# Linear cross-attention followed by a routed low-rank expert mix

A Trainium2 kernel in raw Bass, and a series of changes to it. Each change is traced through the code, then its result is given.

The kernel runs two phases over 32 batches: `attention`, which writes `o_dram`, and `expert_mix`, which reads it back and writes `out`. In each phase every engine issues its own list of calls per step, and the stages of one batch are spread over neighbouring steps, in `attention` by the offsets in `DELAY`. Products are formed from high and low parts in `split_products`. In `attention` the 18 PSUM jobs of `RING` share three slots of two banks beside the accumulator `acc`, and many SBUF operands have two halves picked by batch parity. Nearly all ordering comes from counted semaphores: an instruction increments one on completion, and consumers wait for a count worked out from the batch and group index.

## The inputs

The reference program's inputs, by name, type and shape:

~~~text
x: float32 [32, 128, 1024]
ctx_4096: float32 [32, 128, 1024]
L0_xattn_Wq: float32 [512, 128]
L0_xattn_Wkv: float32 [1024, 128]
L0_xattn_Wout: float32 [128, 512]
L0_xattn_b_out: float32 [128]
L0_xattn_g: float32 [1, 128, 1]
L0_ffn_A: float32 [64, 16, 1024]
L0_ffn_B: float32 [64, 1024, 16]
L0_ffn_Wr: float32 [64, 1024]
~~~

## The kernel

This version passes the check below. Parts that the changes do not touch are left out, as marked.

~~~python
from contextlib import ExitStack
import concourse.bass as bass
from concourse import mybir
F32 = mybir.dt.float32
F32R = mybir.dt.float32r
ALU = mybir.AluOpType
ACT = mybir.ActivationFunctionType
X = mybir.AxisListType.X
P = 128
BANK = 512
BATCHES, N = 32, 1024
HEADS, DH = 8, 64
HD = HEADS * DH
CH = HD // P
NCH = N // P
EXPERTS, RANK, TOPK = 64, 16, 16
KR = EXPERTS * RANK
KCH = KR // P
EPS = 1e-5
MIX_SCALE = 32.0 / RANK
LOWEST = -3.4028234e38
def wait_for(eng, sem, value):
    if isinstance(value, int) and value <= 0:
        return
    eng.wait_ge(sem, value)
def per_row(col, groups, width):
    return col.unsqueeze(2).broadcast_to([col.shape[0], groups, width])
def split_products(pe, out, stat_hi, stat_lo, mov_hi, mov_lo, first, last):
    pe.matmul(out, stat_hi, mov_hi, start=first, stop=False)
    pe.matmul(out, stat_hi, mov_lo, start=False, stop=False)
    return pe.matmul(out, stat_lo, mov_hi, start=False, stop=last)
def attention_weights(nc, ident, ps, w, Wq, Wkv, Wout, b_out, g):
    with ExitStack() as ctx:
        def sb(name, shape, dt=F32):
            return ctx.enter_context(nc.sbuf_tensor(name, shape, dt))
        def sem(name):
            return ctx.enter_context(nc.semaphore(name))
# ... lines 38 to 60 left out
        def _(sp):
            for dst, src in ((wq_raw[:, :, :], Wq.rearrange("(j p) c -> p j c", p=P)),
# ... lines 63 to 67 left out
                             (w["g"][:, :], g.rearrange("a c b -> (a c) b"))):
                sp.dma_start(dst, src).then_inc(weights_loaded, 16)
        @block.gpsimd
        def _(pool):
            pool.memset(w["minus_half"][:, :], -0.5)
            pool.memset(w["one"][:, :], 1.0)
            pool.memset(ident[:, :], 0.0).then_inc(ident_zeroed, 1)
            pool.wait_ge(ident_zeroed, 1)
            pool.affine_select(out=ident[:, :], in_=ident[:, :], compare_op=ALU.not_equal, fill=1.0,
                               base=0, pattern=[[-1, P]], channel_multiplier=1).then_inc(ident_ready, 1)
# ... lines 78 to 123 left out
RING = ["KT0", "Q0", "KT1", "K0", "KT2", "Q1", "KT3", "K1", "Q2",
        "QT0", "K2", "M0", "QT1", "Q3", "QT2", "K3", "QT3", "C0"]
SLOTS = 3
DELAY = {"X": -1, "K": 0, "C": 0, "Q": 0, "KT": 1, "M": 1, "QT": 1, "O": 2}
PER_BATCH = {"K": 4, "C": 1, "Q": 4, "KT": 4, "M": 1, "QT": 4}
FIRST_STEP, FULL_FROM, FULL_TO, STEPS = -1, 4, BATCHES - 2, BATCHES + 2
def attention(nc, ident, ps, w, x, context, o_dram):
    with ExitStack() as ctx:
        def sb(name, shape, dt=F32):
            return ctx.enter_context(nc.sbuf_tensor(name, shape, dt))
        def sem(name):
            return ctx.enter_context(nc.semaphore(name))
# ... lines 136 to 191 left out
        def slot(job):
            return ps[:, RING.index(job) % SLOTS]
        def flat(job):
            return slot(job).rearrange("p a b -> p (a b)")
        acc = ps[:, SLOTS]
        acc_flat = acc.rearrange("p a b -> p (a b)")
        def on(kind, s, edge):
            return not edge or 0 <= s - DELAY[kind] < BATCHES
# ... lines 200 to 220 left out
        STAGES = ("X", "K", "Q", "C", "KT", "M", "QT", "O")
        block = ctx.enter_context(nc.Block())
        @block.sync
        def _(sp):
            def load_context(b, p):
                wait_for(sp, ctx_lo_ready, b - 1)
                wait_for(sp, c_turned, b - 1)
                sp.dma_start(ctx_sb[:, p, :], context[b]).then_inc(ctx_loaded[p], 16)
            def load_x(b, p):
                wait_for(sp, xn_ready, b - 1)
                sp.dma_start(x_sb[:, p, :], x[b]).then_inc(x_loaded[p], 16)
            def step(s, par, edge):
                if not edge or 0 <= s + 1 < BATCHES:
                    load_context(s + 1, 1 - par)
                if not edge or 0 <= s + 2 < BATCHES:
                    load_x(s + 2, par)
                if on("O", s, edge):
                    sp.wait_ge(o_copied, s - 2 + 1)
                    sp.dma_start(o_dram[s - 2], o_sb[:, par, :]).then_inc(o_stored[par], 16)
# ... lines 240 to 244 left out
        def _(pool):
            def rstd_x(b):
                pool.wait_ge(veps_ready, b + 1)
                wait_for(pool, xn_ready, b)
                pool.tensor_tensor(rstd[:, :], veps[:, :], w["minus_half"][:, :], ALU.pow).then_inc(rstd_ready, 1)
            def context_hi(b, p):
                pool.wait_ge(ctx_loaded[p], 8 * (b - p) + 16)
                wait_for(pool, k_made, CH * (b - 1))
                pool.tensor_tensor(ctx_hi[:, p, :], ctx_sb[:, p, :], w["one"][:, 0:1].broadcast_to([P, N]),
                                   ALU.mult).then_inc(ctx_hi_ready, 1)
            def context_lo(b, p):
                pool.wait_ge(ctx_hi_ready, b + 1)
                pool.tensor_tensor(ctx_lo[:, p, :], ctx_sb[:, p, :], ctx_hi[:, p, :].bitcast(F32),
                                   ALU.subtract).then_inc(ctx_lo_ready, 1)
            def x_lo(b, p):
                wait_for(pool, q_made, 4 * (b - 1))
                pool.wait_ge(xn_hi_ready, b + 1)
                pool.tensor_tensor(xn_lo[:, p, :], xn[:, :], xn_hi[:, p, :].bitcast(F32),
                                   ALU.subtract).then_inc(xn_lo_ready, 1)
            def norm_queries(b, p, i):
                pool.wait_ge(q_inv_ready, 4 * b + i + 1)
                v = eq[:, p, 2 * i:2 * i + 2, :].rearrange("p n (h d) -> p (n h) d", d=DH)
                pool.tensor_tensor(v, v, per_row(q_inv[:, i, :], 2 * HEADS, DH), ALU.mult).then_inc(q_normed, 1)
            def keys_lo(b, i):
                pool.wait_ge(kT_hi_ready, 4 * b + i + 1)
                pool.tensor_tensor(kT_lo[:, i % 2, :, :], kT[:, i % 2, :, :], kT_hi[:, i % 2, :, :].bitcast(F32),
                                   ALU.subtract).then_inc(kT_lo_ready, 1)
            def step(s, par, edge):
                X_, K, Q, C, KT, M, QT, O = (on(k, s, edge) for k in STAGES)
                if KT:
                    keys_lo(s - 1, 0)
                if KT:
                    norm_queries(s - 1, 1 - par, 3)
                if KT:
                    keys_lo(s - 1, 1)
                    keys_lo(s - 1, 2)
                    keys_lo(s - 1, 3)
                if X_:
                    rstd_x(s + 1)
                if Q:
                    norm_queries(s, par, 0)
                    norm_queries(s, par, 1)
                if X_:
                    context_hi(s + 1, 1 - par)
                    context_lo(s + 1, 1 - par)
                    x_lo(s + 1, 1 - par)
                if Q:
                    norm_queries(s, par, 2)
            each_step(pool, step)
        @block.scalar
        def _(act):
            def keys_copy(b, i):
                act.wait_ge(kT_turned, 4 * b + i + 1)
                wait_for(act, kT_lo_ready, 4 * b + i - 1)
                act.copy(kT[:, i % 2, :, :], slot(f"KT{i}")).then_inc(kT_copied, 1)
            def keys_hi(b, i):
                act.wait_ge(kT_copied, 4 * b + i + 1)
                wait_for(act, t_part, 4 * b + i - 1)
                act.copy(kT_hi[:, i % 2, :, :], kT[:, i % 2, :, :]).then_inc(kT_hi_ready, 1)
            def query_hi(b, j):
                act.wait_ge(q_turned, 4 * b + j + 1)
                wait_for(act, o_part, 4 * b + j - 1)
                act.copy(q_hi[:, j % 2, :], flat(f"QT{j}")).then_inc(q_hi_ready, 1)
            def exp_queries(b, p, i):
                act.wait_ge(q_shifted, 4 * b + i + 1)
                v = eq[:, p, 2 * i:2 * i + 2, :]
                act.activation(v, v, ACT.Exp).then_inc(q_exp, 1)
            def exp_keys(b, p, i):
                act.wait_ge(k_min_ready, 4 * b + i + 1)
                act.activation(ek[:, p, i, :], flat(f"K{i}"), ACT.Exp, bias=k_min[:, p, i:i + 1], scale=-1.0,
                               accum_out=k_sum[:, p, i:i + 1]).then_inc(k_exp, 1)
            def output(b, p):
                act.wait_ge(o_part, 4 * b + 4)
                if not isinstance(b, int) or b >= 2:
                    act.wait_ge(o_stored[p], 8 * (b - p))
                act.activation(o_sb[:, p, :], acc_flat, ACT.Identity, bias=w["bias"][:, 0:1],
                               scale=1.0).then_inc(o_copied, 1)
            def weighted_hi(b):
                act.wait_ge(t_part, 4 * b + 4)
                wait_for(act, m_made, b)
                act.copy(t_hi[:, :], acc[:, 0]).then_inc(t_hi_ready, 1)
            def folded_hi(b):
                act.wait_ge(m_scaled, 2 * b + 2)
                wait_for(act, o_part, 4 * b)
                act.copy(m_hi[:, :, :], m_full[:, :, :]).then_inc(m_hi_ready, 1)
            def norm_x(b, p):
                act.wait_ge(shift_ready, b + 1)
                wait_for(act, xn_lo_ready, b)
                act.activation(xn[:, :], x_sb[:, p, :], ACT.Identity, bias=shift[:, 0:1],
                               scale=rstd[:, 0:1]).then_inc(xn_ready, 1)
            def x_hi(b, p):
                act.wait_ge(xn_ready, b + 1)
                wait_for(act, q_made, 4 * (b - 1))
                act.copy(xn_hi[:, p, :], xn[:, :]).then_inc(xn_hi_ready, 1)
            def context_turned_hi(b):
                act.wait_ge(c_turned, b + 1)
                wait_for(act, t_part, 4 * b)
                act.copy(cT_hi[:, :, :].rearrange("p a b -> p (a b)"), flat("C0")).then_inc(cT_hi_ready, 1)
            def step(s, par, edge):
                X_, K, Q, C, KT, M, QT, O = (on(k, s, edge) for k in STAGES)
                if KT:
                    keys_copy(s - 1, 0)
                    keys_hi(s - 1, 0)
                if O:
                    output(s - 2, par)
                if KT:
                    keys_copy(s - 1, 1)
                if Q:
                    exp_queries(s, par, 0)
                if KT:
                    keys_hi(s - 1, 1)
                    keys_copy(s - 1, 2)
                if K:
                    exp_keys(s, par, 0)
                if KT:
                    keys_hi(s - 1, 2)
                    keys_copy(s - 1, 3)
                if Q:
                    exp_queries(s, par, 1)
                if KT:
                    keys_hi(s - 1, 3)
                if K:
                    exp_keys(s, par, 1)
                if QT:
                    query_hi(s - 1, 0)
                if KT:
                    weighted_hi(s - 1)
                if Q:
                    exp_queries(s, par, 2)
                if K:
                    exp_keys(s, par, 2)
                if M:
                    folded_hi(s - 1)
                if X_:
                    norm_x(s + 1, 1 - par)
                if QT:
                    query_hi(s - 1, 1)
                if X_:
                    x_hi(s + 1, 1 - par)
                if QT:
                    query_hi(s - 1, 2)
                if Q:
                    exp_queries(s, par, 3)
                if QT:
                    query_hi(s - 1, 3)
                if K:
                    exp_keys(s, par, 3)
                if C:
                    context_turned_hi(s)
            each_step(act, step)
        @block.vector
        def _(dve):
            def query_lo(b, j):
                dve.wait_ge(q_hi_ready, 4 * b + j + 1)
                dve.tensor_tensor(q_lo[:, j % 2, :], flat(f"QT{j}"), q_hi[:, j % 2, :].bitcast(F32),
                                  ALU.subtract).then_inc(q_lo_ready, 1)
            def shift_queries(b, p, i):
                dve.wait_ge(q_made, 4 * b + i + 1)
                src = flat(f"Q{i}").rearrange("p (g d) -> p g d", d=DH)
                dve.tensor_reduce(q_max[:, i, :], src, X, ALU.max).then_inc(q_max_ready, 1)
                dve.wait_ge(q_max_ready, 4 * b + i + 1)
                dst = eq[:, p, 2 * i:2 * i + 2, :].rearrange("p n (h d) -> p (n h) d", d=DH)
                dve.tensor_tensor(dst, src, per_row(q_max[:, i, :], 2 * HEADS, DH),
                                  ALU.subtract).then_inc(q_shifted, 1)
            def sum_queries(b, p, i):
                dve.wait_ge(q_exp, 4 * b + i + 1)
                v = eq[:, p, 2 * i:2 * i + 2, :].rearrange("p n (h d) -> p (n h) d", d=DH)
                dve.tensor_reduce(q_sum[:, i, :], v, X, ALU.add).then_inc(q_summed, 1)
                dve.wait_ge(q_summed, 4 * b + i + 1)
                wait_for(dve, q_normed, 4 * b + i - 3)
                dve.reciprocal(q_inv[:, i, :], q_sum[:, i, :]).then_inc(q_inv_ready, 1)
            def min_keys(b, p, i):
                dve.wait_ge(k_made, 4 * b + i + 1)
                dve.tensor_reduce(k_min[:, p, i:i + 1], flat(f"K{i}"), X, ALU.min).then_inc(k_min_ready, 1)
            def stats_x(b, p):
                dve.wait_ge(x_loaded[p], 8 * (b - p) + 16)
                for h in range(2):
                    dve.bn_stats(stats[:, h, :], x_sb[:, p, h * BANK:(h + 1) * BANK]).then_inc(x_stats, 1)
                dve.drain()
                dve.bn_aggr(mv[:, :], stats[:, :, :]).then_inc(x_mean_ready, 1)
                dve.wait_ge(x_mean_ready, b + 1)
                wait_for(dve, rstd_ready, b)
                dve.tensor_scalar(veps[:, :], mv[:, 1:2], EPS, None, ALU.add).then_inc(veps_ready, 1)
            def shift_x(b):
                dve.wait_ge(rstd_ready, b + 1)
                wait_for(dve, xn_ready, b)
                dve.scalar_tensor_tensor(out=shift[:, :], in0=mv[:, 0:1], scalar=-1.0, in1=rstd[:, :],
                                         op0=ALU.mult, op1=ALU.mult).then_inc(shift_ready, 1)
            def scale_m(b, p):
                dve.wait_ge(k_exp, 4 * b + 4)
                dve.reciprocal(k_inv[:, :], k_sum[:, p, :]).then_inc(k_inv_ready, 1)
                dve.wait_ge(k_inv_ready, b + 1)
                dve.wait_ge(m_made, b + 1)
                wait_for(dve, m_lo_ready, b)
                made = flat("M0").rearrange("p (j h c) -> p j h c", j=CH, h=2)
                for h in range(2):
                    r = slice(h * DH, (h + 1) * DH)
                    dve.scalar_tensor_tensor(out=m_full[r, :, :], in0=made[r, :, h, :], scalar=DH ** -0.5,
                                             in1=per_row(k_inv[r, :], CH, P), op0=ALU.mult,
                                             op1=ALU.mult).then_inc(m_scaled, 1)
            def weighted_lo(b):
                dve.wait_ge(t_hi_ready, b + 1)
                dve.tensor_tensor(t_lo[:, :], acc[:, 0], t_hi[:, :].bitcast(F32), ALU.subtract).then_inc(t_lo_ready, 1)
            def folded_lo(b):
                dve.wait_ge(m_hi_ready, b + 1)
                dve.tensor_tensor(m_lo[:, :, :], m_full[:, :, :], m_hi[:, :, :].bitcast(F32),
                                  ALU.subtract).then_inc(m_lo_ready, 1)
            def context_turned_lo(b):
                dve.wait_ge(cT_hi_ready, b + 1)
                dve.tensor_tensor(cT_lo[:, :, :].rearrange("p a b -> p (a b)"), flat("C0"),
                                  cT_hi[:, :, :].rearrange("p a b -> p (a b)").bitcast(F32),
                                  ALU.subtract).then_inc(cT_lo_ready, 1)
            def step(s, par, edge):
                X_, K, Q, C, KT, M, QT, O = (on(k, s, edge) for k in STAGES)
                if Q:
                    shift_queries(s, par, 0)
                if KT:
                    sum_queries(s - 1, 1 - par, 3)
                if K:
                    min_keys(s, par, 0)
                if Q:
                    shift_queries(s, par, 1)
                    sum_queries(s, par, 0)
                if K:
                    min_keys(s, par, 1)
                if X_:
                    stats_x(s + 1, 1 - par)
                if Q:
                    shift_queries(s, par, 2)
                if QT:
                    query_lo(s - 1, 0)
                if KT:
                    weighted_lo(s - 1)
                if K:
                    min_keys(s, par, 2)
                if M:
                    scale_m(s - 1, 1 - par)
                if X_:
                    shift_x(s + 1)
                if Q:
                    sum_queries(s, par, 1)
                if M:
                    folded_lo(s - 1)
                if QT:
                    query_lo(s - 1, 1)
                if Q:
                    shift_queries(s, par, 3)
                if QT:
                    query_lo(s - 1, 2)
                if K:
                    min_keys(s, par, 3)
                if QT:
                    query_lo(s - 1, 3)
                if Q:
                    sum_queries(s, par, 2)
                if C:
                    context_turned_lo(s)
            each_step(dve, step)
        @block.tensor
        def _(pe):
            def keys(s, par, i, edge):
# ... lines 506 to 509 left out
                for n in range(2):
                    c = slice(n * BANK, (n + 1) * BANK)
                    last = split_products(pe, out[:, n], w["k_hi"][:, i * P:(i + 1) * P], w["k_lo"][:, i * P:(i + 1) * P],
                                          ctx_hi[:, par, c], ctx_lo[:, par, c], True, True)
# ... lines 514 to 524 left out
            def turn_query(s, par, j, edge):
                wait_slot(pe, f"QT{j}", s, edge)
                pe.wait_ge(q_normed, 4 * (s - 1) + 4)
                out = flat(f"QT{j}")
# ... lines 529 to 531 left out
            def turn_keys(s, par, i, edge):
                wait_slot(pe, f"KT{i}", s, edge)
                pe.wait_ge(k_exp, 4 * (s - 1) + 4)
                out = slot(f"KT{i}")
# ... lines 536 to 575 left out
            def step(s, par, edge):
                X_, K, Q, C, KT, M, QT, O = (on(k, s, edge) for k in STAGES)
                if KT:
                    turn_keys(s, par, 0, edge)
                if Q:
                    queries(s, par, 0, edge)
                if O:
                    add_output(s - 2, 3)
                if KT:
                    turn_keys(s, par, 1, edge)
                if K:
                    keys(s, par, 0, edge)
                if KT:
                    turn_keys(s, par, 2, edge)
                if Q:
                    queries(s, par, 1, edge)
                if KT:
                    add_weighted(s - 1, 0)
                    turn_keys(s, par, 3, edge)
                if K:
                    keys(s, par, 1, edge)
                if KT:
                    add_weighted(s - 1, 1)
                if Q:
                    queries(s, par, 2, edge)
                if KT:
                    add_weighted(s - 1, 2)
                if QT:
                    turn_query(s, par, 0, edge)
                if KT:
                    add_weighted(s - 1, 3)
                if K:
                    keys(s, par, 2, edge)
                if M:
                    fold(s, edge)
                if QT:
                    turn_query(s, par, 1, edge)
                if Q:
                    queries(s, par, 3, edge)
                if QT:
                    turn_query(s, par, 2, edge)
                    add_output(s - 1, 0)
                if K:
                    keys(s, par, 3, edge)
                if QT:
                    add_output(s - 1, 1)
                    turn_query(s, par, 3, edge)
                if C:
                    turn_context(s, par, edge)
                if QT:
                    add_output(s - 1, 2)
            each_step(pe, step)
GROUPS = ((0, EXPERTS + 2 * P), (EXPERTS + 2 * P, EXPERTS + 5 * P), (EXPERTS + 5 * P, EXPERTS + 8 * P))
A_JOBS = 1 + KCH
WEIGHT_JOBS = A_JOBS + KCH
def expert_mix(nc, ident, ps, w, x, o_dram, A, B, Wr, out):
    with ExitStack() as ctx:
        def sb(name, shape, dt=F32):
            return ctx.enter_context(nc.sbuf_tensor(name, shape, dt))
        def sem(name):
            return ctx.enter_context(nc.semaphore(name))
# ... lines 637 to 668 left out
        RAW = len(raw)
# ... lines 670 to 684 left out
        OT = YT = XT = ps[:, 0]
        HT = ps[:, 1, 0]
        H = [ps[:, 2, 0], ps[:, 2, 1], ps[:, 1, 1]]
        R = ps[:, 3]
        flat = "p a b -> p (a b)"
        def weight_slot(n):
            pair = ((2, 3, 1) if n < A_JOBS else (3, 0, 1))[n % 3]
            width = EXPERTS if n == 0 else P
            return ps[:, pair].rearrange("p a (b c) -> p (a b) c", c=P)[:, :, 0:width]
        def weight_part(i, n):
            if n == 0:
                return ra[i][:, :, 0:EXPERTS]
            if n < A_JOBS:
                return ra[i][:, :, EXPERTS + (n - 1) * P:EXPERTS + n * P]
            return wb[i][:, n - A_JOBS, :].rearrange("q (p j) -> q j p", j=NCH)
        def weight_jobs(t, place):
            return {(-1, "o"): range(0, 4), (-1, "y"): range(4, 7), (-1, "x"): range(7, A_JOBS),
                    (0, "scores"): range(A_JOBS, WEIGHT_JOBS)}.get((t, place), ()) if isinstance(t, int) else ()
        def order_rows(eng, op, m):
            n = A_JOBS + m
            eng.wait_ge(raw_loaded[n % RAW], 16 * (n // RAW + 1))
            if m >= 2:
                eng.wait_ge(w_turned, n - 2 + 1)
            op(b_rows[:, m % 2, :, :].rearrange("p j (k r) -> p k j r", k=8),
               raw[n % RAW].rearrange("p (k j r) -> p k j r", k=8, j=NCH)).then_inc(b_ordered[m % 2], 1)
        def each_step(eng, step):
            for t in (-1, 0, 1, 2):
# ... lines 712 to 719 left out
        def _(sp):
            def load(b, p):
                wait_for(sp, o_turned, b - 1)
                sp.dma_start(o_sb[:, p, :], o_dram[b]).then_inc(o_loaded[p], 16)
                wait_for(sp, x2_ready, b - 1)
                sp.dma_start(x_sb[:, p, :], x[b]).then_inc(x_loaded[p], 16)
            def load_weights():
                a_v = A.rearrange("k r d -> (k r) d")
                for n in range(WEIGHT_JOBS):
# ... lines 729 to 738 left out
                    else:
                        m = n - A_JOBS
                        dst = raw[n % RAW].rearrange("p (k m) -> p k m", k=8)
                        src = B[m * 8:(m + 1) * 8].rearrange("k (p j) r -> p k (j r)", j=NCH)
                    sp.dma_start(dst, src).then_inc(raw_loaded[n % RAW], 16)
                for i in range(2):
                    sp.wait_ge(b_ordered[i], KCH // 2)
            def step(t, par, mix, ahead, rest_):
                if ahead and (not isinstance(t, int) or t + 2 < BATCHES):
                    load(t + 2, par)
                if rest_:
                    sp.wait_ge(added, t)
                    sp.dma_start(out[t - 1], out_sb[:, :]).then_inc(stored, 16)
            load(0, 0)
# ... lines 753 to 762 left out
        def _(pool):
            def step(t, par, mix, ahead, rest_):
                if ahead:
                    b = t + 1
                    pool.wait_ge(var_ready, b + 1)
                    wait_for(pool, y_ready, b)
                    pool.tensor_tensor(rstd_c[:, :], var_c[:, :], w["minus_half"][:, 0:1].broadcast_to([P, NCH]),
                                       ALU.pow).then_inc(rstd_c_ready, 1)
                    pool.wait_ge(veps_ready, b + 1)
                    wait_for(pool, xn_ready, b)
                    pool.tensor_tensor(rstd[:, :], veps[:, :], w["minus_half"][:, :], ALU.pow).then_inc(rstd_ready, 1)
            each_step(pool, step)
        @block.scalar
        def _(act):
            def weights(t, place):
                for n in weight_jobs(t, place):
                    m = n - A_JOBS
                    if m >= 0 and m % 2 == 0 and m + 2 < KCH:
                        order_rows(act, act.copy, m + 2)
                    act.wait_ge(w_turned, n + 1)
                    act.copy(weight_part(0, n), weight_slot(n)).then_inc(w_hi_ready, 1)
            def turned_hidden(t, half):
                act.wait_ge(h_turned, 2 * t + half + 1)
                wait_for(act, r_made, t)
                dst = hT_hi[:, half * 4:half * 4 + 4, :].rearrange(flat)
                act.copy(dst, HT).then_inc(h_hi_ready, 1)
            def step(t, par, mix, ahead, rest_):
                b = t + 1
                if isinstance(t, int) and t == 0:
                    order_rows(act, act.copy, 0)
                weights(t, "scores")
                if mix:
                    act.wait_ge(neg_top_ready, t + 1)
                    wait_for(act, gate_step, 3 * t)
                    act.activation(e_all[:, :], score[:, :], ACT.Exp, bias=neg_top[:, 0:1],
                                   scale=1.0).then_inc(e_all_ready, 1)
                if ahead:
                    act.wait_ge(o_turned, b + 1)
                    wait_for(act, x_turned, b)
                    act.activation(work[:, :], OT.rearrange(flat), ACT.Square).then_inc(squared, 1)
                if mix:
                    act.wait_ge(top_step, 2 * t + 2)
                    wait_for(act, gate_step, 3 * t)
                    act.activation(e_rest[:, :], rest[:, 1, :], ACT.Exp, bias=neg_top[:, 0:1],
                                   scale=1.0).then_inc(e_rest_ready, 1)
                weights(t, "o")
                if ahead:
                    act.wait_ge(shift_ready, b + 1)
                    act.wait_ge(y_turned, b + 1)
                    act.activation(work[:, :], x2[:, 1 - par, :], ACT.Identity, bias=shift[:, 0:1],
                                   scale=rstd[:, 0:1]).then_inc(xn_ready, 1)
                weights(t, "y")
                if mix:
                    turned_hidden(t, 0)
                if ahead:
                    act.wait_ge(x_turned, b + 1)
                    wait_for(act, h_made, 3 * b)
                    act.copy(xT_hi[:, :, :].rearrange(flat), XT.rearrange(flat)).then_inc(x_hi_ready, 1)
                weights(t, "x")
                if mix:
                    turned_hidden(t, 1)
            each_step(act, step)
        @block.vector
        def _(dve):
            def weights(t, place):
                for n in weight_jobs(t, place):
                    m = n - A_JOBS
                    if m >= 0 and m % 2 == 1 and m + 2 < KCH:
                        order_rows(dve, dve.tensor_copy, m + 2)
                    dve.wait_ge(w_hi_ready, n + 1)
                    dve.tensor_tensor(weight_part(1, n), weight_slot(n), weight_part(0, n).bitcast(F32),
                                      ALU.subtract).then_inc(w_lo_ready, 1)
            def gate_hidden(t, g):
                dve.wait_ge(h_made, 3 * t + g + 1)
                if g == 0:
                    dve.wait_ge(gates_ready, t + 1)
                wait_for(dve, h_turned, 2 * t - 1 if g == 0 else 2 * t)
                lo, hi = (max(c - EXPERTS, 0) for c in GROUPS[g])
                k0, k1 = lo // RANK, hi // RANK
                c0 = EXPERTS if g == 0 else 0
                dve.tensor_tensor(hg[:, lo:hi].rearrange("p (k r) -> p k r", r=RANK),
                                  H[g][:, c0:c0 + hi - lo].rearrange("p (k r) -> p k r", r=RANK),
                                  per_row(gate[:, k0:k1], k1 - k0, RANK), ALU.mult).then_inc(h_gated, 1)
            def turned_hidden(t, half):
                dve.wait_ge(h_hi_ready, 2 * t + half + 1)
                c = slice(half * 4, half * 4 + 4)
                dve.tensor_tensor(hT_lo[:, c, :].rearrange(flat), HT, hT_hi[:, c, :].rearrange(flat).bitcast(F32),
                                  ALU.subtract).then_inc(h_lo_ready, 1)
            def top_scores(t):
                dve.wait_ge(h_made, 3 * t + 1)
                wait_for(dve, e_all_ready, t)
                dve.tensor_copy(score[:, :], H[0][:, 0:EXPERTS]).then_inc(scores_copied, 1)
                dve.drain()
                dve.max(top[:, 0, :], score[:, :]).then_inc(top_step, 1)
                dve.wait_ge(top_step, 2 * t + 1)
                wait_for(dve, e_rest_ready, t)
                dve.tensor_scalar(neg_top[:, :], top[:, 0, 0:1], -1.0, None, ALU.mult).then_inc(neg_top_ready, 1)
                dve.match_replace(rest[:, 0, :], top[:, 0, :], score[:, :], LOWEST)
                dve.drain()
                dve.max(top[:, 1, :], rest[:, 0, :])
                dve.drain()
                dve.match_replace(rest[:, 1, :], top[:, 1, :], rest[:, 0, :], LOWEST).then_inc(top_step, 1)
# ... lines 865 to 868 left out
                dve.wait_ge(gate_step, 3 * t + 1)
                dve.tensor_reduce(gate_sum[:, :], gate_raw[:, :], X, ALU.add).then_inc(gate_step, 1)
                dve.wait_ge(gate_step, 3 * t + 2)
                dve.reciprocal(gate_inv[:, :], gate_sum[:, :]).then_inc(gate_step, 1)
                dve.wait_ge(gate_step, 3 * t + 3)
                dve.tensor_scalar(gate[:, :], gate_raw[:, :], gate_inv[:, 0:1], MIX_SCALE, ALU.mult,
                                  ALU.mult).then_inc(gates_ready, 1)
            def step(t, par, mix, ahead, rest_):
                b, p = t + 1, 1 - par
                if isinstance(t, int) and t == 0:
                    order_rows(dve, dve.tensor_copy, 1)
                weights(t, "scores")
                if mix:
                    top_scores(t)
                if ahead:
                    dve.wait_ge(squared, b + 1)
                    dve.tensor_reduce(var_c[:, :], work[:, :].rearrange("p (n c) -> p n c", c=P), X,
                                      ALU.add).then_inc(var_sum, 1)
                    dve.wait_ge(var_sum, b + 1)
                    dve.tensor_scalar(var_c[:, :], var_c[:, :], 1.0 / P, EPS, ALU.mult, ALU.add).then_inc(var_ready, 1)
                if mix:
                    gates(t)
                if ahead:
                    dve.wait_ge(rstd_c_ready, b + 1)
                    dve.tensor_tensor(work[:, :].rearrange("p (n c) -> p n c", c=P),
                                      OT.rearrange("p a (b c) -> p (a b) c", c=P), per_row(rstd_c[:, :], NCH, P),
                                      ALU.mult).then_inc(y_ready, 1)
                if mix:
                    gate_hidden(t, 0)
                weights(t, "o")
                if rest_:
                    dve.wait_ge(r_made, t)
                    wait_for(dve, stored, 16 * (t - 1))
                    dve.tensor_tensor(out_sb[:, :], R.rearrange(flat), x2[:, 1 - par, :], ALU.add).then_inc(added, 1)
                if ahead:
                    dve.wait_ge(y_turned, b + 1)
                    dve.wait_ge(x_loaded[p], 8 * (b - p) + 16)
                    wait_for(dve, xn_ready, b - 1)
                    wait_for(dve, added, b - 1)
                    dve.scalar_tensor_tensor(out=x2[:, p, :], in0=YT.rearrange(flat), scalar=w["g"][:, 0:1],
                                             in1=x_sb[:, p, :], op0=ALU.mult, op1=ALU.add).then_inc(x2_ready, 1)
                    dve.wait_ge(x2_ready, b + 1)
                    for h in range(2):
                        dve.bn_stats(stats[:, h, :], x2[:, p, h * BANK:(h + 1) * BANK]).then_inc(x2_stats, 1)
                    dve.drain()
                    dve.bn_aggr(mv[:, :], stats[:, :, :]).then_inc(x2_mean, 1)
                    dve.wait_ge(x2_mean, b + 1)
                    dve.tensor_scalar(veps[:, :], mv[:, 1:2], EPS, None, ALU.add).then_inc(veps_ready, 1)
                    dve.wait_ge(rstd_ready, b + 1)
                    dve.scalar_tensor_tensor(out=shift[:, :], in0=mv[:, 0:1], scalar=-1.0, in1=rstd[:, :],
                                             op0=ALU.mult, op1=ALU.mult).then_inc(shift_ready, 1)
                weights(t, "y")
                if mix:
                    gate_hidden(t, 1)
                    turned_hidden(t, 0)
                    gate_hidden(t, 2)
                if ahead:
                    dve.wait_ge(x_hi_ready, b + 1)
                    dve.tensor_tensor(xT_lo[:, :, :].rearrange(flat), XT.rearrange(flat),
                                      xT_hi[:, :, :].rearrange(flat).bitcast(F32), ALU.subtract).then_inc(x_lo_ready, 1)
                weights(t, "x")
                if mix:
                    turned_hidden(t, 1)
            each_step(dve, step)
        @block.tensor
        def _(pe):
            def turn(dst, src, done):
                for n in range(src.shape[1] // P):
                    last = pe.transpose(dst[:, n * P:(n + 1) * P], src[:, n * P:(n + 1) * P], ident[:, :])
                last.then_inc(done, 1)
            def weights(t, place):
                for n in weight_jobs(t, place):
                    m = n - A_JOBS
                    if m >= 0:
                        pe.wait_ge(b_ordered[m % 2], m // 2 + 1)
                    else:
                        pe.wait_ge(raw_loaded[n % RAW], 16 * (n // RAW + 1))
                    if n >= 3:
                        pe.wait_ge(w_lo_ready, n - 2)
                    rows = slice(0, EXPERTS if n == 0 else P)
                    for j in range(NCH):
                        src = b_rows[:, m % 2, j, :] if m >= 0 else raw[n % RAW][rows, j * P:(j + 1) * P]
                        last = pe.transpose(weight_slot(n)[:, j, :], src, ident[rows, rows])
                    last.then_inc(w_turned, 1)
            def hidden(g, chunks):
                c0, c1 = GROUPS[g]
                for n in chunks:
                    last = split_products(pe, H[g][:, 0:c1 - c0], xT_hi[:, n, :], xT_lo[:, n, :],
                                          ra_hi[:, n, c0:c1], ra_lo[:, n, c0:c1], n == 0, n == NCH - 1)
                return last
            def result(chunks):
                for q in chunks:
                    for d in range(2):
                        last = split_products(pe, R[:, d], hT_hi[:, q, :], hT_lo[:, q, :],
                                              b_hi[:, q, d * BANK:(d + 1) * BANK],
                                              b_lo[:, q, d * BANK:(d + 1) * BANK], q == 0, q == KCH - 1)
                return last
            def step(t, par, mix, ahead, rest_):
                b, p = t + 1, 1 - par
                if mix:
                    if isinstance(t, int) and t == 0:
                        pe.wait_ge(w_lo_ready, A_JOBS)
                    pe.wait_ge(x_lo_ready, t + 1)
                    wait_for(pe, h_gated, 3 * (t - 1) + 1)
                    hidden(0, range(NCH)).then_inc(h_made, 1)
                weights(t, "scores")
                if isinstance(t, int) and t == 0:
                    pe.wait_ge(w_lo_ready, WEIGHT_JOBS)
                if ahead:
                    pe.wait_ge(o_loaded[p], 8 * (b - p) + 16)
                    if not mix:
                        wait_for(pe, x_lo_ready, b)
                    turn(OT.rearrange(flat), o_sb[:, p, :], o_turned)
                weights(t, "o")
                if rest_:
                    pe.wait_ge(h_lo_ready, 2 * t)
                    result(range(KCH // 2, KCH)).then_inc(r_made, 1)
                if mix:
                    wait_for(pe, h_gated, 3 * (t - 1) + 2)
                    hidden(1, range(NCH // 2))
                if ahead:
                    pe.wait_ge(y_ready, b + 1)
                    turn(YT.rearrange(flat), work[:, :], y_turned)
                weights(t, "y")
                if mix:
                    hidden(1, range(NCH // 2, NCH)).then_inc(h_made, 1)
                    wait_for(pe, h_gated, 3 * (t - 1) + 3)
                    hidden(2, range(NCH // 2))
                    pe.wait_ge(h_gated, 3 * t + 2)
                    wait_for(pe, h_lo_ready, 2 * t)
                    turn(HT, hg[:, 0:BANK], h_turned)
                    hidden(2, range(NCH // 2, NCH)).then_inc(h_made, 1)
                    pe.wait_ge(h_lo_ready, 2 * t + 1)
                    wait_for(pe, added, t)
                    result(range(1))
                if ahead:
                    pe.wait_ge(xn_ready, b + 1)
                    pe.wait_ge(x2_ready, b + 1)
                    turn(XT.rearrange(flat), work[:, :], x_turned)
                weights(t, "x")
                if mix:
                    pe.wait_ge(h_gated, 3 * t + 3)
                    turn(HT, hg[:, BANK:2 * BANK], h_turned)
                    result(range(1, KCH // 2))
            each_step(pe, step)
def xattn_ffn(nc, x, context, Wq, Wkv, Wout, b_out, g, A, B, Wr, out):
    o_dram = nc.dram_tensor("attention_out", (BATCHES, P, N), F32).ap()
    with ExitStack() as ctx:
        def sb(name, shape, dt=F32):
            return ctx.enter_context(nc.sbuf_tensor(name, shape, dt))
        ps = ctx.enter_context(nc.psum_tensor("ps", [P, 4, 2, BANK], F32))
# ... lines 1020 to 1022 left out
        with ExitStack() as first:
            for name, width in (("q", HD), ("k", HD), ("z", 2 * HD)):
                for part in ("hi", "lo"):
                    w[f"{name}_{part}"] = first.enter_context(nc.sbuf_tensor(f"w_{name}_{part}", [P, width], F32R))
# ... lines 1027 to 1029 left out
_INS = ["x", "ctx_4096", "L0_xattn_Wq", "L0_xattn_Wkv", "L0_xattn_Wout", "L0_xattn_b_out", "L0_xattn_g",
        "L0_ffn_A", "L0_ffn_B", "L0_ffn_Wr"]
def kernel(**inputs):
# ... lines 1033 to 1038 left out
    for name in _INS:
        a = _np.ascontiguousarray(inputs[name])
        arrays[f"in_{name}"] = a
        args.append(nc.dram_tensor(f"in_{name}", a.shape, _mybir.dt.from_np(a.dtype), kind="ExternalInput").ap())
    args.append(nc.dram_tensor("out_0", (BATCHES, P, N), F32, kind="ExternalOutput").ap())
# ... lines 1044 to 1047 left out
~~~

## The check

Each version is built for the chip and then run in the instruction-level simulator with its race detector on. The run must end, and the outputs must be finite and agree with the reference within bounds. A version can fail by a data race (a PSUM bank conflict among them), a semaphore race, a deadlock, NaN or inf, wrong values, a read of memory that it has not written, or a refusal by the build. The simulator fills memory that was never written with NaN and refuses most reads of bytes that still belong to an earlier tile.

## Change 1, to the kernel above

~~~diff
--- before.py
+++ after.py
@@ -904,7 +904,6 @@
                     dve.wait_ge(y_turned, b + 1)
                     dve.wait_ge(x_loaded[p], 8 * (b - p) + 16)
                     wait_for(dve, xn_ready, b - 1)
-                    wait_for(dve, added, b - 1)
                     dve.scalar_tensor_tensor(out=x2[:, p, :], in0=YT.rearrange(flat), scalar=w["g"][:, 0:1],
                                              in1=x_sb[:, p, :], op0=ALU.mult, op1=ALU.add).then_inc(x2_ready, 1)
                     dve.wait_ge(x2_ready, b + 1)
~~~

The change removes the DVE wait on `added` that stood before the `scalar_tensor_tensor` writing `x2[:, p, :]`. Two things are to be checked: whether the DVE add into `out_sb` has finished reading that half of `x2` before the overwrite without `added`, and whether `xn_ready` at `b - 1` still covers ScalarE's last read of that half.

At step `t` DVE issues `dve.tensor_tensor(out_sb[:, :], R.rearrange(flat), x2[:, 1 - par, :], ALU.add)`, then writes `x2[:, p, :]`, where `b, p = t + 1, 1 - par`. Both name the same half. The add signals its end through `added`, which it raises to `t`, that is `b - 1`. Of the waits left, `y_turned` leads back to `y_ready`, which DVE raises before `gate_hidden(t, 0)` and before the add. PE's `wait_for(pe, added, t)` stands after its `YT` transposes, so `y_turned` covers only the add of step `t - 1`. `x_loaded[p]` counts a load, and `xn_ready` at `b - 1` comes from ScalarE's step `t - 2`. The Trainium skill's page on DVE perf modes calls the gap between Vector ops a start-to-start gap and not a fence, so queue order supplies no edge.

ScalarE reads `x2` once per batch and then raises `xn_ready`. Its last read of this half is for batch `b - 2`, which brings the count to `b - 1`, so that wait still covers it.

At `t = 1`, `b = 2` and `p = 0`: the overwrite of half 0 of `x2` is unordered against the add's read of it.

Verdict: it fails with a data race.

Result: the version failed with a data race.

~~~text
RaceCondition: Single-core race (core 0)
WRITE(x2) without proper synchronization with prior op READ(x2) which is DVE instruction #1205, but this WRITE is only synchronized with DVE instructions through #1203.
Prior Instruction I-4146 : DVE TensorTensor wait:S[r_made]>=1 out=[dt.float32@out_sb_set:[[1024, 128], [1, 1024]]] in=[dt.float32@ps_set+3072:[[4096, 128], [1, 1024]], dt.float32@x2_set:[[2048, 128], [1, 1024]]] op=AluOpType.add  update:S[added]++1
[cut]
~~~

## Change 2, to the kernel above

~~~diff
--- before.py
+++ after.py
@@ -777,8 +777,8 @@
             def weights(t, place):
                 for n in weight_jobs(t, place):
                     m = n - A_JOBS
-                    if m >= 0 and m % 2 == 0 and m + 2 < KCH:
-                        order_rows(act, act.copy, m + 2)
+                    if m >= 0 and (m + 1) % 2 == 0 and m + 1 < KCH:
+                        order_rows(act, act.copy, m + 1)
                     act.wait_ge(w_turned, n + 1)
                     act.copy(weight_part(0, n), weight_slot(n)).then_inc(w_hi_ready, 1)
             def turned_hidden(t, half):
@@ -827,8 +827,8 @@
             def weights(t, place):
                 for n in weight_jobs(t, place):
                     m = n - A_JOBS
-                    if m >= 0 and m % 2 == 1 and m + 2 < KCH:
-                        order_rows(dve, dve.tensor_copy, m + 2)
+                    if m >= 0 and (m + 1) % 2 == 1 and m + 1 < KCH:
+                        order_rows(dve, dve.tensor_copy, m + 1)
                     dve.wait_ge(w_hi_ready, n + 1)
                     dve.tensor_tensor(weight_part(1, n), weight_slot(n), weight_part(0, n).bitcast(F32),
                                       ALU.subtract).then_inc(w_lo_ready, 1)
@@ -875,8 +875,6 @@
                                   ALU.mult).then_inc(gates_ready, 1)
             def step(t, par, mix, ahead, rest_):
                 b, p = t + 1, 1 - par
-                if isinstance(t, int) and t == 0:
-                    order_rows(dve, dve.tensor_copy, 1)
                 weights(t, "scores")
                 if mix:
                     top_scores(t)
@@ -983,15 +981,13 @@
                 if rest_:
                     pe.wait_ge(h_lo_ready, 2 * t)
                     result(range(KCH // 2, KCH)).then_inc(r_made, 1)
-                if mix:
-                    wait_for(pe, h_gated, 3 * (t - 1) + 2)
-                    hidden(1, range(NCH // 2))
                 if ahead:
                     pe.wait_ge(y_ready, b + 1)
                     turn(YT.rearrange(flat), work[:, :], y_turned)
                 weights(t, "y")
                 if mix:
-                    hidden(1, range(NCH // 2, NCH)).then_inc(h_made, 1)
+                    wait_for(pe, h_gated, 3 * (t - 1) + 2)
+                    hidden(1, range(NCH)).then_inc(h_made, 1)
                     wait_for(pe, h_gated, 3 * (t - 1) + 3)
                     hidden(2, range(NCH // 2))
                     pe.wait_ge(h_gated, 3 * t + 2)
~~~

The change issues each `order_rows` call after job 0's from the preceding weight job, drops DVE's initial one, and gathers `hidden(1, ...)` into one run after the `YT` transposes. Two things are to be checked: whether every `b_rows` job is ordered once, with no wait cycle among `w_turned`, `b_ordered` and `w_hi_ready`, and whether `y_ready` can be reached without any result of `hidden(1, ...)`.

`KCH` is 8, and the `scores` jobs run `m` = 0 to 7. ScalarE orders 0 at `t == 0`, then at `m` = 1, 3, 5 orders 2, 4, 6. DVE at `m` = 0, 2, 4, 6 orders 1, 3, 5, 7. Each job is ordered once, and each `b_ordered` half reaches 4. Ordering `m + 1` waits `w_turned` at 9 + m, the end of PE's job `m - 1`, the last reader of that half. On the queues it stands behind work for `m - 1`, whose `w_hi_ready` and `w_lo_ready` need no turn past that of `m - 1`. PE's job `m + 1` needs that ordering and `w_lo_ready` at `n - 2`. Every turn leads back to turns of lower jobs, so no circle forms.

DVE raises `y_ready` after `top_scores`, `gates` and `rstd_c_ready`. `top_scores` waits `h_made` at 3t + 1, which `hidden(0, ...)` gives, and the square comes from `o_turned`. `gate_hidden(t, 1)`, which waits 3t + 2, is issued after the `y_ready` multiply. The run now sits between the `YT` transposes and `hidden(2, ...)`, still the second `h_made` of the step, and its bank `ps[:, 2, 1]` is not in `YT`.

Verdict: it passes the check.

Result: the version passed the check.

## Change 3, to the kernel above

~~~diff
--- before.py
+++ after.py
@@ -273,9 +273,7 @@
                 X_, K, Q, C, KT, M, QT, O = (on(k, s, edge) for k in STAGES)
                 if KT:
                     keys_lo(s - 1, 0)
-                if KT:
                     norm_queries(s - 1, 1 - par, 3)
-                if KT:
                     keys_lo(s - 1, 1)
                     keys_lo(s - 1, 2)
                     keys_lo(s - 1, 3)
@@ -353,16 +351,15 @@
                     exp_queries(s, par, 0)
                 if KT:
                     keys_hi(s - 1, 1)
+                if K:
+                    exp_keys(s, par, 0)
+                if KT:
                     keys_copy(s - 1, 2)
-                if K:
-                    exp_keys(s, par, 0)
-                if KT:
                     keys_hi(s - 1, 2)
                     keys_copy(s - 1, 3)
+                    keys_hi(s - 1, 3)
                 if Q:
                     exp_queries(s, par, 1)
-                if KT:
-                    keys_hi(s - 1, 3)
                 if K:
                     exp_keys(s, par, 1)
                 if QT:
@@ -375,11 +372,10 @@
                     exp_keys(s, par, 2)
                 if M:
                     folded_hi(s - 1)
+                if QT:
+                    query_hi(s - 1, 1)
                 if X_:
                     norm_x(s + 1, 1 - par)
-                if QT:
-                    query_hi(s - 1, 1)
-                if X_:
                     x_hi(s + 1, 1 - par)
                 if QT:
                     query_hi(s - 1, 2)
@@ -398,11 +394,13 @@
                 dve.wait_ge(q_hi_ready, 4 * b + j + 1)
                 dve.tensor_tensor(q_lo[:, j % 2, :], flat(f"QT{j}"), q_hi[:, j % 2, :].bitcast(F32),
                                   ALU.subtract).then_inc(q_lo_ready, 1)
-            def shift_queries(b, p, i):
+            def max_queries(b, i):
                 dve.wait_ge(q_made, 4 * b + i + 1)
                 src = flat(f"Q{i}").rearrange("p (g d) -> p g d", d=DH)
                 dve.tensor_reduce(q_max[:, i, :], src, X, ALU.max).then_inc(q_max_ready, 1)
+            def shift_queries(b, p, i):
                 dve.wait_ge(q_max_ready, 4 * b + i + 1)
+                src = flat(f"Q{i}").rearrange("p (g d) -> p g d", d=DH)
                 dst = eq[:, p, 2 * i:2 * i + 2, :].rearrange("p n (h d) -> p (n h) d", d=DH)
                 dve.tensor_tensor(dst, src, per_row(q_max[:, i, :], 2 * HEADS, DH),
                                   ALU.subtract).then_inc(q_shifted, 1)
@@ -410,16 +408,17 @@
                 dve.wait_ge(q_exp, 4 * b + i + 1)
                 v = eq[:, p, 2 * i:2 * i + 2, :].rearrange("p n (h d) -> p (n h) d", d=DH)
                 dve.tensor_reduce(q_sum[:, i, :], v, X, ALU.add).then_inc(q_summed, 1)
+            def invert_sums(b, i):
                 dve.wait_ge(q_summed, 4 * b + i + 1)
                 wait_for(dve, q_normed, 4 * b + i - 3)
                 dve.reciprocal(q_inv[:, i, :], q_sum[:, i, :]).then_inc(q_inv_ready, 1)
             def min_keys(b, p, i):
                 dve.wait_ge(k_made, 4 * b + i + 1)
                 dve.tensor_reduce(k_min[:, p, i:i + 1], flat(f"K{i}"), X, ALU.min).then_inc(k_min_ready, 1)
-            def stats_x(b, p):
+            def stats_x(b, p, h):
                 dve.wait_ge(x_loaded[p], 8 * (b - p) + 16)
-                for h in range(2):
-                    dve.bn_stats(stats[:, h, :], x_sb[:, p, h * BANK:(h + 1) * BANK]).then_inc(x_stats, 1)
+                dve.bn_stats(stats[:, h, :], x_sb[:, p, h * BANK:(h + 1) * BANK]).then_inc(x_stats, 1)
+            def mean_x(b):
                 dve.drain()
                 dve.bn_aggr(mv[:, :], stats[:, :, :]).then_inc(x_mean_ready, 1)
                 dve.wait_ge(x_mean_ready, b + 1)
@@ -457,19 +456,29 @@
             def step(s, par, edge):
                 X_, K, Q, C, KT, M, QT, O = (on(k, s, edge) for k in STAGES)
                 if Q:
+                    max_queries(s, 0)
+                if KT:
+                    invert_sums(s - 1, 2)
+                if Q:
                     shift_queries(s, par, 0)
                 if KT:
                     sum_queries(s - 1, 1 - par, 3)
                 if K:
                     min_keys(s, par, 0)
+                if Q:
+                    max_queries(s, 1)
+                if KT:
+                    invert_sums(s - 1, 3)
                 if Q:
                     shift_queries(s, par, 1)
                     sum_queries(s, par, 0)
                 if K:
                     min_keys(s, par, 1)
                 if X_:
-                    stats_x(s + 1, 1 - par)
-                if Q:
+                    stats_x(s + 1, 1 - par, 0)
+                if Q:
+                    max_queries(s, 2)
+                    invert_sums(s, 0)
                     shift_queries(s, par, 2)
                 if QT:
                     query_lo(s - 1, 0)
@@ -480,19 +489,26 @@
                 if M:
                     scale_m(s - 1, 1 - par)
                 if X_:
-                    shift_x(s + 1)
-                if Q:
-                    sum_queries(s, par, 1)
+                    stats_x(s + 1, 1 - par, 1)
                 if M:
                     folded_lo(s - 1)
+                if X_:
+                    mean_x(s + 1)
                 if QT:
                     query_lo(s - 1, 1)
-                if Q:
+                if X_:
+                    shift_x(s + 1)
+                if Q:
+                    max_queries(s, 3)
                     shift_queries(s, par, 3)
+                if K:
+                    min_keys(s, par, 3)
+                if Q:
+                    sum_queries(s, par, 1)
                 if QT:
                     query_lo(s - 1, 2)
-                if K:
-                    min_keys(s, par, 3)
+                if Q:
+                    invert_sums(s, 1)
                 if QT:
                     query_lo(s - 1, 3)
                 if Q:
~~~

The change splits the query maximum, query sum and `x` statistics helpers on DVE and reorders the DVE and ScalarE steps around them. Two things are to be checked: whether Pool's `norm_queries` and `rstd_x` get `q_inv_ready` and `veps_ready` without a wait cycle through PE, and whether `q_sum`, `q_inv`, `stats` and `mv` keep their values until their last reads.

Pool issues `norm_queries(s - 1, 1 - par, 3)` ahead of `rstd_x(s + 1)`. Its `invert_sums(s - 1, 3)` has only `q_made` 4s + 2 and `k_made` 4s + 1 ahead from PE's step s, given by `queries(s, par, 1, edge)` and `keys(s, par, 0, edge)`. PE issues both before `turn_query`, which waits `q_normed` at 4s. Ahead of `mean_x`, `invert_sums(s, 0)` asks `q_normed` for 4s - 3, from Pool's previous step. `invert_sums(s, 1)` stands behind `shift_x`, whose `rstd_ready` Pool gives before `norm_queries(s, par, 1)`. `invert_sums(s, 2)` stands behind `max_queries(s + 1, 0)`, and Pool issues `x_lo` for that batch before `norm_queries(s, par, 2)`. DVE's `query_lo(s - 1, 1)` now stands ahead of `shift_x`, and ScalarE's `query_hi(s - 1, 1)`, which feeds it, now stands ahead of `norm_x`. No circle closes.

Between each `invert_sums` and its group's next `sum_queries` stands a `q_max_ready` wait on a later `max_queries`. The Trainium skill's PSUM page gives VectorE a strict FIFO queue, so the `q_sum` read is over. `q_normed` at 4b + i - 3 is Pool's last read of that `q_inv` group. `dve.drain()` idles DVE before `bn_aggr`, closing both `stats` writes and the earlier `mv` reads. The `x_mean_ready` wait closes the `stats` read.

Verdict: it passes the check.

Result: the version passed the check.

## Change 4, on top of change 2

~~~diff
--- before.py
+++ after.py
@@ -777,8 +777,8 @@
             def weights(t, place):
                 for n in weight_jobs(t, place):
                     m = n - A_JOBS
-                    if m >= 0 and (m + 1) % 2 == 0 and m + 1 < KCH:
-                        order_rows(act, act.copy, m + 1)
+                    if m >= 0 and m % 2 == 0 and m + 2 < KCH:
+                        order_rows(act, act.copy, m + 2)
                     act.wait_ge(w_turned, n + 1)
                     act.copy(weight_part(0, n), weight_slot(n)).then_inc(w_hi_ready, 1)
             def turned_hidden(t, half):
~~~

The change returns ScalarE's `order_rows` calls to two jobs ahead at even `m`, while DVE keeps ordering one job ahead. Two things are to be checked: whether the two engines together order every job from 0 to `KCH - 1` exactly once, and whether each write to a `b_rows` half follows the `w_turned` of its previous job without a wait cycle with PE.

`KCH` is 8. ScalarE orders job 0 at `t == 0`, and at `m` = 0, 2, 4 the line `order_rows(act, act.copy, m + 2)` orders 2, 4, 6; at `m` = 6 the bound `m + 2 < KCH` stops it. DVE at `m` = 0, 2, 4, 6 orders 1, 3, 5, 7. The eight jobs are each ordered once, half 0 by ScalarE and half 1 by DVE, and both `b_ordered` counts end at 4.

`order_rows` for job k waits `w_turned` at `n - 2 + 1`, which is 8 + k, so PE has finished job k - 2, the last reader of that half. PE's job k - 2 had itself waited for the earlier write through `b_ordered`. For ScalarE at even `m` this value is 10 + m, the same that `act.wait_ge(w_turned, n + 1)` asks next for its copy, so it adds no new dependence. DVE orders `m + 1` behind its subtraction for `m - 1`, which needs the turn of `m - 1` and ScalarE's copy of it. PE's job k needs ordering k and `w_lo_ready` at k + 7, job k - 3. Every turn leads back to turns of earlier jobs, and no circle exists.

Verdict: it passes the check.

Result: the version passed the check.

## Change 5, on top of change 3

~~~diff
--- before.py
+++ after.py
@@ -273,18 +273,21 @@
                 X_, K, Q, C, KT, M, QT, O = (on(k, s, edge) for k in STAGES)
                 if KT:
                     keys_lo(s - 1, 0)
+                if KT:
                     norm_queries(s - 1, 1 - par, 3)
+                if KT:
                     keys_lo(s - 1, 1)
                     keys_lo(s - 1, 2)
                     keys_lo(s - 1, 3)
-                if X_:
-                    rstd_x(s + 1)
                 if Q:
                     norm_queries(s, par, 0)
-                    norm_queries(s, par, 1)
                 if X_:
                     context_hi(s + 1, 1 - par)
                     context_lo(s + 1, 1 - par)
+                    rstd_x(s + 1)
+                if Q:
+                    norm_queries(s, par, 1)
+                if X_:
                     x_lo(s + 1, 1 - par)
                 if Q:
                     norm_queries(s, par, 2)
~~~

The change moves Pool's `rstd_x(s + 1)` after `norm_queries(s, par, 0)`, `context_hi` and `context_lo`, puts `norm_queries(s, par, 1)` after it, and divides one `KT` condition into three. Two things are to be checked: whether every wait ahead of `rstd_x` can be met before DVE's `shift_x` needs `rstd_ready`, and whether PE has finished reading the `ctx_hi` and `ctx_lo` halves when Pool rewrites them.

Ahead of `rstd_x(s + 1)` Pool now has three calls more. `norm_queries(s, par, 0)` waits `q_inv_ready` at 4s + 1, raised by `invert_sums(s, 0)`, which DVE issues well before `shift_x(s + 1)`; that call asks `q_normed` only for 4s - 3, from Pool's previous step. `context_hi` waits `ctx_loaded` for batch s + 1 and `k_made` at 4s. SP starts that load on `ctx_lo_ready` and `c_turned` at s, both from earlier steps. `context_lo` waits Pool's own `ctx_hi_ready`. `rstd_x` then needs `veps_ready` at s + 2 from `mean_x(s + 1)`, also issued before `shift_x`, and `xn_ready` at s + 1 from the previous batch. None of these needs `rstd_ready` at s + 2, so `shift_x` gets it.

Pool writes half `1 - par` for batch s + 1, while `keys` in step s reads `ctx_hi[:, par, c]` and `ctx_lo[:, par, c]`. The last readers of half `1 - par` are the key products of batch s - 1. With `CH` = 4 and four `k_made` counts per batch, `CH * (b - 1)` = 4s means those four are done. The `ctx_lo` write follows `ctx_hi_ready`, hence the same wait. The three `KT` tests share one value.

Verdict: it passes the check.

Result: the version passed the check.

## Change 6, on top of change 3

~~~diff
--- before.py
+++ after.py
@@ -277,14 +277,15 @@
                     keys_lo(s - 1, 1)
                     keys_lo(s - 1, 2)
                     keys_lo(s - 1, 3)
-                if X_:
-                    rstd_x(s + 1)
                 if Q:
                     norm_queries(s, par, 0)
-                    norm_queries(s, par, 1)
                 if X_:
                     context_hi(s + 1, 1 - par)
                     context_lo(s + 1, 1 - par)
+                    rstd_x(s + 1)
+                if Q:
+                    norm_queries(s, par, 1)
+                if X_:
                     x_lo(s + 1, 1 - par)
                 if Q:
                     norm_queries(s, par, 2)
~~~

The change reorders Pool's step so that `context_hi` and `context_lo` precede `rstd_x`, with `norm_queries(s, par, 1)` between `rstd_x` and `x_lo`. Two things are to be checked: whether `q_inv_ready` for query group 0 arrives on DVE without depending on `rstd_ready`, and whether `ctx_loaded` and `k_made` still guard the loaded context and the `ctx_hi` and `ctx_lo` halves.

`norm_queries(s, par, 0)` waits `q_inv_ready` at 4s + 1, which `invert_sums(s, 0)` raises on DVE. In DVE's step that call stands before `stats_x(s + 1, 1 - par, 1)`, `mean_x(s + 1)` and `shift_x(s + 1)`. The only waits on `rstd_ready` in this step are in `mean_x`, for the previous batch's count, and in `shift_x`, for s + 2. So group 0's inverse comes without Pool's new `rstd_x`. `norm_queries(s, par, 1)` needs `invert_sums(s, 1)`, which stands behind `shift_x`, and Pool issues it after `rstd_x`. The order on the two queues agrees.

For `b = 2`, `p = 0`, `context_hi` waits `ctx_loaded[0]` at 8 * 2 + 16 = 32, two loads of 16, for batches 0 and 2. It also waits `k_made` at 4, the four key products of batch 0, which read half 0 of `ctx_hi` and `ctx_lo`. `context_lo` waits `ctx_hi_ready` at 3 and so inherits both. SP reloads half 0 of `ctx_sb` for batch 4 only after `ctx_lo_ready` reaches 3, when batch 2 has been split, and after `c_turned` reaches 3. These lines move together with their calls, so the guards stay whole.

Verdict: it passes the check.

Result: the version passed the check.

## Change 7, on top of change 6

~~~diff
--- before.py
+++ after.py
@@ -352,15 +352,16 @@
                     exp_queries(s, par, 0)
                 if KT:
                     keys_hi(s - 1, 1)
+                    keys_copy(s - 1, 2)
                 if K:
                     exp_keys(s, par, 0)
                 if KT:
-                    keys_copy(s - 1, 2)
                     keys_hi(s - 1, 2)
                     keys_copy(s - 1, 3)
+                if Q:
+                    exp_queries(s, par, 1)
+                if KT:
                     keys_hi(s - 1, 3)
-                if Q:
-                    exp_queries(s, par, 1)
                 if K:
                     exp_keys(s, par, 1)
                 if QT:
~~~

The change moves ScalarE's `keys_copy(s - 1, 2)` ahead of `exp_keys(s, par, 0)`, and `exp_queries(s, par, 1)` ahead of `keys_hi(s - 1, 3)`. Two things are to be checked: whether `kT_turned` and `kT_lo_ready` reach the counts for `keys_copy(s - 1, 2)` without `k_exp` from `exp_keys(s, par, 0)`, and whether `q_shifted` for group 1 arrives without `kT_hi_ready` from `keys_hi(s - 1, 3)`.

`keys_copy(s - 1, 2)` waits `kT_turned` at 4s - 1 and `kT_lo_ready` at 4s - 3. PE's `turn_keys(s, par, 2, edge)` waits `k_exp` at 4s, which is the exponentials of batch s - 1 and not `exp_keys(s, par, 0)`. In `RING`, `KT2` has index 4 and slot 1, the slot that `Q0` held; `K0` has index 3 and slot 0, which passes to `KT3`. So the turn does not need `K0` consumed. `kT_lo_ready` at 4s - 3 is Pool's `keys_lo(s - 1, 0)`, which waits for `keys_hi(s - 1, 0)`, earlier on ScalarE. Pool's call before it needs `invert_sums(s - 1, 2)`, behind `max_queries(s, 0)` and no key exponential of batch s.

`exp_queries(s, par, 1)` waits `q_shifted` at 4s + 2, from DVE's `shift_queries(s, par, 1)` on `q_made` at 4s + 2. PE issues `queries(s, par, 1, edge)` ahead of `turn_keys(s, par, 3, edge)`, so `keys_hi(s - 1, 3)` is not needed for it. Just before that shift, `invert_sums(s - 1, 3)` asks `q_normed` only for 4s - 4, from Pool's previous step. ScalarE then reaches `keys_hi(s - 1, 3)`.

Verdict: it passes the check.

Result: the version passed the check.
